# A change to a kernel

A Trainium2 kernel in raw Bass. Each change is traced through the code before it is run; then its result is given, and at the end why.

## The inputs

From the reference program:

~~~python
kernel_name = 'mk_flamingo_gated_d2_seqx_r8_b286d2'
~~~

The reference program's inputs, by name, type and shape:

~~~text
x: float32 [4, 256, 128]
ctx_512: float32 [4, 512, 64]
g_xattn: float32 [2]
g_ffn: float32 [2]
L0_xattn_Wk: float32 [128, 128]
L0_xattn_bk: float32 [128]
L0_xattn_Wq: float32 [128, 128]
L0_xattn_bq: float32 [128]
L0_xattn_Wv: float32 [128, 128]
L0_xattn_bv: float32 [128]
L0_xattn_Wck: float32 [64, 128]
L0_xattn_bck: float32 [128]
L0_xattn_Wcq: float32 [128, 128]
L0_xattn_bcq: float32 [128]
L0_xattn_Wcv: float32 [64, 128]
L0_xattn_bcv: float32 [128]
L0_xattn_Wp: float32 [128, 128]
L0_xattn_bp: float32 [128]
L0_ffn_gate_w: float32 [8, 128]
L0_ffn_wi_gate: float32 [8, 512, 128]
L0_ffn_wi_up: float32 [8, 512, 128]
L0_ffn_wo: float32 [8, 128, 512]
L1_xattn_Wq: float32 [128, 128]
L1_xattn_bq: float32 [128]
L1_xattn_Wk: float32 [64, 128]
L1_xattn_bk: float32 [128]
L1_xattn_Wv: float32 [64, 128]
L1_xattn_bv: float32 [128]
L1_ffn_Wg: float32 [8, 128]
L1_ffn_bg: float32 [8]
L1_ffn_w1: float32 [8, 256, 128]
L1_ffn_w2: float32 [8, 128, 128]
~~~

## The kernel

This version passes the check below. Parts that the changes do not touch are left out, as marked.

~~~python
from contextlib import ExitStack
import concourse.bass as bass
from concourse import mybir
F32 = mybir.dt.float32
BF16 = mybir.dt.bfloat16
U32 = mybir.dt.uint32
ALU = mybir.AluOpType
ACT = mybir.ActivationFunctionType
AX = mybir.AxisListType
P = 128
BANK = 512
EPS = 1e-5
# ... lines 13 to 17 left out
def flamingo_gated_kernel(nc, a, out):
    B, S, D = a["x"].shape
    SC, DC = a["ctx_512"].shape[1:]
    H = 16
    HD = D // H
    SCALE = float(HD) ** -0.5
    NT = B * S // P
    QT = S // P
    NC = B * SC // P
    CT = SC // P
    TOK = B * S
    E = a["L0_ffn_gate_w"].shape[0]
# ... lines 30 to 40 left out
    HA = HD + 1
    QUAD = 4
    ZW = 4 * (D + 1)
    NPT = 2 * 3 * QUAD
    P_BATCHES = 3
    S2_BANK, S2_RING = 4, 3
    ctx = ExitStack()
    with ctx:
        def sb(name, shape, dt=F32):
            return ctx.enter_context(nc.sbuf_tensor(name, shape, dt))
        def sem(name):
            return ctx.enter_context(nc.semaphore(name))
# ... lines 53 to 57 left out
        w_p = sb("w_p", [P, D])
# ... lines 59 to 66 left out
        b1_row = sb("b1_row", [1, D])
        b_col = sb("b_col", [P, 3])
        b1_col = sb("b1_col", [P, 1])
# ... lines 70 to 73 left out
        tanh_g = sb("tanh_g", [P, 4])
        gw_rows = sb("gw_rows", [E, 2, D])
        gw_t = sb("gw_t", [P, 2, E])
        ident = sb("ident", [P, P])
# ... lines 78 to 90 left out
        h_t = sb("h_t", [P, TOK])
# ... lines 92 to 98 left out
        v_aug = sb("v_aug", [P, NT + NC, H, HA])
# ... lines 100 to 102 left out
        p_slots = [x.rearrange("p (s n) -> p s n", n=BANK)[:, i, :]
# ... lines 104 to 108 left out
        ot_sb = sb("ot_sb", [P, BANK])
# ... lines 110 to 114 left out
        o_rec = sb("o_rec", [P, 2, 2 * QT, QUAD])
        o_n = sb("o_n", [P, 2, 2 * QT, QUAD, HD])
        y_sb, y_t = h_sb, h_t
# ... lines 118 to 171 left out
        psum = ctx.enter_context(nc.psum_tensor("psum", [P, 8 * BANK], F32))
        def bank(i, n=1):
            return psum[:, i * BANK:(i + n) * BANK]
# ... lines 175 to 179 left out
        in_late = sem("in_late")
# ... lines 181 to 198 left out
        s1_free = sem("s1_free")
        split_in = sem("split_in")
        mrow_in = [sem(f"mrow_in{n}") for n in range(2 * B)]
        s2_full = sem("s2_full")
        p_in = sem("p_in")
        masked = sem("masked")
        pv_done = sem("pv_done")
# ... lines 206 to 217 stand in the diff
        x3_in = sem("x3_in")
        x4_in = sem("x4_in")
        ht_full = [sem(f"ht_full{i}") for i in range(4)]
        ht_act = [sem(f"ht_act{i}") for i in range(4)]
        ht_dve = [sem(f"ht_dve{i}") for i in range(4)]
# ... lines 223 to 259 left out
        def linker(eng, s):
            count = [0]
            def link(ins):
                count[0] += 1
                ins.then_inc(s, 1)
                eng.wait_ge(s, count[0])
# ... lines 266 to 284 left out
        def units_of(part):
            first = PP * (part % 2)
            u = [("cross", part, t, pair) for t in range(QT) for pair in range(first, first + PP)]
            u += [("late", part, 1, g) for g in range(first // 2, (first + PP) // 2)]
            return u + [("early", part, 0, first // 4)]
        TURN_LAG = 2
        N1 = len(units_of(0))
        pass1 = []
        for n in range(NPART):
            u = units_of(n)
            if n:
                u.insert(TURN_LAG, ("turn", n - 1))
            pass1 += u
        pass1.append(("turn", NPART - 1))
        turn_at = {u[1]: i for i, u in enumerate(pass1) if u[0] == "turn"}
        split_after = {b: max(i for i, u in enumerate(pass1) if u[0] != "turn" and u[1] == b)
                       for b in range(NPART)}
        LEAD = N1 + 7
        def pass1_before(step):
            return min(len(pass1), LEAD + -(-step * (N1 + 1) // (3 * PP)))
        NHEAD = B * H
        def q_cols(kind):
            return kind * S
        def k_cols(kind):
            return kind * S
# ... lines 310 to 316 stand in the diff
            return [a["L0_ffn_wi_gate"][e].rearrange("(n f) d -> f n d", f=P),
                    a["L0_ffn_wi_up"][e].rearrange("(n f) d -> f n d", f=P),
                    a["L0_ffn_wo"][e].rearrange("d (n f) -> d n f", f=P)]
        block = ctx.enter_context(nc.Block())
        O_BANK = 7
        TAKE_AT = 0
# ... lines 323 to 327 left out
        N_IN_LATE = 11
        N_IN_WCK, N_IN_WQ, N_IN_W = 2, 6, 6
        UNITS1 = [(s, e) for s in range(NHT) for e in range(E)]
        CHOOSE_AFTER, WEIGH_AFTER = 2, 3
        HALF_AFTER = 1
# ... lines 333 to 340 stand in the diff
            for r in range(NPROD):
                yield every(qcat, b, r), parts[:, b, Q_PART[r], 0:QW]
        def lay_out_k(b, first, end):
            for r in range(NPROD):
                yield every(kcat, b, r)[:, :, first:end], parts[:, b, K_PART[r], QW + first:QW + end]
        SPLIT_DVE = 2
        def wait_laid(eng, b):
            eng.wait_ge(cat_in[b], 16 * 2 * NPROD)
            if b == 0:
                eng.wait_ge(self_in, 16 * NPROD)
        NG = NHEAD // QUAD
# ... lines 352 to 365 stand in the diff
            return 6 * (head // 2) + 2 * part + head % 2
        @block.sync
        def _(sp):
            x_in, c_in = a["x"].rearrange("b (t p) d -> p (b t) d", p=P), a["ctx_512"].rearrange("b (t p) d -> p (b t) d", p=P)
            sp.dma_start(x_sb[:, 0:QT, :], x_in[:, 0:QT, :]).then_inc(in_x[0], 16)
# ... lines 371 to 373 left out
            sp.dma_start(x_sb[:, QT:NT, :], x_in[:, QT:NT, :]).then_inc(in_x[1], 16)
# ... lines 375 to 387 left out
            for dst, src in lay_out_k(0, S, KW):
# ... lines 389 to 393 left out
            for dst, src in lay_out_k(0, 0, S):
                sp.dma_start(dst, src).then_inc(self_in, 16)
            count = [0]
            def load(dst, src):
                sp.dma_start(dst, src).then_inc(in_late, 16)
                count[0] += 1
            def load_late():
                load(w_p[:, :], a["L0_xattn_Wp"])
# ... lines 402 to 417 left out
            for n in range(NPART):
                sp.wait_ge(s1_free, turn_at[n] + 1)
# ... lines 420 to 431 left out
                if n in (2, 3):
                    for rows, w in zero_rows[n - 2:n - 1]:
                        n_each = rows.shape[0] * rows.shape[1] // P // w
                        sp.dma_start(rows.rearrange("r d -> (r d)").rearrange("(p m w) -> p m w", p=P, w=w),
                                     zeros[:, 0:w].unsqueeze(1).to_broadcast([P, n_each, w])).then_inc(zeroed, 16)
                if n == 4:
                    sp.wait_ge(s2_full, 3 * H * 2)
# ... lines 439 to 470 left out
        def _(pool):
# ... lines 472 to 483 left out
            def rstd_group(i, first, end):
                tiles = slice(first, end)
                pool.wait_ge(stats_in[i], end)
# ... lines 487 to 512 left out
            link(pool.tensor_scalar(rank_off[:, :], rank_off[:, :], CAPACITY - 0.5, float(TOK), ALU.is_ge, ALU.mult))
            const(pool.tensor_scalar(rank_off[:, :], rank_off[:, :], -1.0, None, ALU.add))
            for k in range(2):
                const(pool.memset(slot_base[:, k, :], float(k * CAPACITY - 1)))
            const(pool.memset(v_aug[:, :, :, HD:HA], 1.0))
# ... lines 518 to 526 left out
            def normalise(n):
                pool.wait_ge(rec_in, n + 1)
                link(pool.tensor_tensor(o_n[:, n % 2].rearrange("p k h d -> p (k h) d"),
                                        o_sb[:, n % 2].rearrange("p k h d -> p (k h) d")[:, :, 0:HD],
                                        o_rec[:, n % 2].rearrange("p k h -> p (k h)").unsqueeze(2)
                                        .to_broadcast([P, 2 * QT * QUAD, HD]), ALU.mult))
                b, at = n // (H // QUAD), n % (H // QUAD) * QUAD * HD
                pool.tensor_tensor(y_sb[:, QT * b:QT * (b + 1), at:at + QUAD * HD],
                                   o_n[:, n % 2, 0:QT].rearrange("p t h d -> p t (h d)"),
                                   o_n[:, n % 2, QT:2 * QT].rearrange("p t h d -> p t (h d)"),
                                   ALU.add).then_inc(y_in, 1)
            def add_bias():
                pool.wait_ge(in_late, 16 * N_IN_LATE)
                pool.wait_ge(tanh_in, 1)
                link(pool.tensor_scalar(bp_g[:, :], b_p[:, :], tanh_g[:, 0:1], None, ALU.mult))
                pool.tensor_tensor(x1_sb[:, :, :], x_sb[:, :, :], bp_g[:, :].unsqueeze(1).to_broadcast([P, NT, D]),
                                   ALU.add).then_inc(xb_in, 1)
            for head in range(NHEAD):
                if head == 5 * QUAD:
                    add_bias()
                pool.wait_ge(p_in, s2_place[unit_of(head, 0)] + 1)
# ... lines 548 to 576 stand in the diff
            for t in range(EARLY, NT):
                for k in range(2):
                    put(t, k)
            pool.wait_ge(back_in, 2)
# ... lines 581 to 591 left out
        def _(act):
            link = linker(act, act_step)
            count = [0]
            def load(dst, src):
                act.dma_start(dst, src).then_inc(in_w, 16)
                count[0] += 1
            act.dma_start(w_ck[0:DC, :], a["L0_xattn_Wck"]).then_inc(in_wck, 16)
            act.dma_start(w_ck[DC:DC + 1, :], a["L0_xattn_bck"].unsqueeze(0)).then_inc(in_wck, 16)
            for c, name in ((B_Q, "bq"), (B_CQ, "bcq"), (B_K, "bk")):
                act.dma_start(b_rows[c:c + 1, :], a["L0_xattn_" + name].unsqueeze(0)).then_inc(in_wq, 16)
# ... lines 602 to 606 left out
            for j, (kind, i) in enumerate(jobs):
                if j == job_at("k", 0) + 1:
                    load(w_v[:, :], a["L0_xattn_Wv"])
                    load(b_v[DC:DC + 1, :], a["L0_xattn_bv"].unsqueeze(0))
                    load(w_cv[0:DC, :], a["L0_xattn_Wcv"])
                    load(w_cv[DC:DC + 1, :], a["L0_xattn_bcv"].unsqueeze(0))
# ... lines 613 to 625 left out
                elif kind == "xt":
                    act.activation(h_t[:, i * S:(i + 1) * S], src[:, 0:S], ACT.Copy).then_inc(job_act, 1)
# ... lines 628 to 637 left out
                elif kind == "v":
                    act.activation(v_aug[:, QT * i:QT * (i + 1), :, 0:HD],
                                   src[:, 0:QT * D].rearrange("p (t h d) -> p t h d", t=QT, h=H),
                                   ACT.Copy).then_inc(job_act, 1)
                elif kind == "cv":
                    act.activation(v_aug[:, NT + CT * i:NT + CT * (i + 1), :, 0:HD],
                                   src.rearrange("p (t h d) -> p t h d", t=CT, h=H), ACT.Copy).then_inc(job_act, 1)
                else:
                    act.activation(dst[:, QW + S:XW], src[:, :], ACT.Copy).then_inc(job_act, 1)
# ... lines 647 to 650 left out
            act.activation(tanh_g[:, :], gates[:, :], ACT.Tanh).then_inc(tanh_in, 1)
            def take_values(n):
                act.wait_ge(pv_done, n + 1)
                if n >= 1:
                    act.wait_ge(o_full, n)
                act.activation(ot_sb[:, :], bank(O_BANK), ACT.Copy).then_inc(ot_in, 1)
            act.wait_ge(parts_in, B)
            parts_under = {}
            for i in range(N_P_PARTS):
                for n in range(i * 2 * BANK // (3 * XW), ((i + 1) * 2 * BANK - 1) // (3 * XW) + 1):
                    if n not in parts_under.values():
                        parts_under[NPT - N_P_PARTS + i] = n
            def take_sums(n):
                act.wait_ge(o_full, n + 1)
                if n >= 2:
                    act.wait_ge(y_in, n - 1)
                act.activation(o_sb[:, n % 2], s2_bank(ot_place[n]).rearrange("p (k h c) -> p k h c", k=2 * QT, h=QUAD)
                               [:, :, :, 0:HA], ACT.Copy).then_inc(p_in, 1)
            for u in range(3 * NHEAD):
                head, w = 2 * (u // 6) + u % 2, (S + P if u % 6 < 2 else BANK)
                if u in parts_under:
                    wait_laid(act, parts_under[u])
                act.wait_ge(s2_full, u + 1)
                if u >= NPT and u % (3 * QUAD) == 0:
                    act.wait_ge(pv_done, u // (3 * QUAD) - 1)
# ... lines 676 to 689 stand in the diff
            def weigh(layer):
                act.wait_ge(gap_in[layer], 2 - layer)
                act.activation(e_gap[:, :], gap[:, :], ACT.Exp).then_inc(e_gap_in[layer], 1)
            def take_weights(e, j):
# ... lines 694 to 747 left out
            for s in range(NHT):
                act.wait_ge(q1_full, s + 1)
                act.activation(q1_t[:, s, :], bank(4 + s), ACT.Identity,
                               bias=b1_col[:, :]).then_inc(q1_act, 1)
# ... lines 752 to 759 left out
        def _(dve):
# ... lines 761 to 774 left out
            def normalise(i, s, x):
                dve.wait_ge(rstd_in[i], s + 1)
                for t in range(*groups_of(i)[s]):
                    dve.tensor_scalar(h_sb[:, t, :], x[:, t, :], ln_mv[:, t, 0:1], ln_rstd[:, t:t + 1],
                                      ALU.subtract, ALU.mult).then_inc(h_in[i], 1)
# ... lines 780 to 790 left out
            def split(b, first, end, last):
                cols = slice(first, end)
                link(dve.tensor_copy(parts[:, b, 0, cols], qk[:, b, cols]))
                ins = dve.tensor_tensor(qk_r[:, b, cols], qk[:, b, cols], parts[:, b, 0, cols], ALU.subtract)
# ... lines 795 to 799 left out
                link(dve.tensor_copy(parts[:, b, 1, cols], qk_r[:, b, cols]))
                ins = dve.tensor_tensor(parts[:, b, 2, cols], qk_r[:, b, cols], parts[:, b, 1, cols], ALU.subtract)
                ins.then_inc(parts_in if last else early_in, 1)
            dve.wait_ge(job_act, taken_count(job_at("ck", 0)))
            split(0, QW + S, XW, False)
            statistics(0, 2, x_sb)
            normalise(0, 1, x_sb)
            dve.wait_ge(job_act, taken_count(job_at("q", 0)))
            split(0, 0, QW, False)
            normalise(0, 2, x_sb)
            dve.wait_ge(job_act, taken_count(job_at("k", 0)))
            split(0, QW, QW + S, True)
# ... lines 812 to 814 left out
            def split_max(n):
                dve.wait_ge(s1_free, split_after[n] + 1)
                whole = nmax[:, n % 2].rearrange("p t r q k -> p (t r) (q k)")
                part = [nmax_p[:, n % 2, :, i, :] for i in range(3)]
                link(dve.tensor_copy(part[0], whole))
                link(dve.tensor_tensor(nmax_r[:, :, :], whole, part[0], ALU.subtract))
                link(dve.tensor_copy(part[1], nmax_r[:, :, :]))
                dve.tensor_tensor(part[2], nmax_r[:, :, :], part[1], ALU.subtract).then_inc(split_in, 1)
            def divide(n):
                dve.wait_ge(p_in, ot_place[n] + 1)
# ... lines 825 to 836 stand in the diff
                if u[0] == "turn":
                    if u[1] >= 2:
                        dve.wait_ge(mrow_in[u[1] - 2], 16 * PAR)
                    dve.tensor_copy(nmax_t[:, u[1] % 2, :],
                                    src[0:2 * PAR * 3 * PP, 0:S // 2].bitcast(BF16)).then_inc(s1_free, 1)
                else:
# ... lines 843 to 846 left out
                    dve.tensor_reduce(dst[:, :, n * g:n * (g + 1)],
                                      src.rearrange("p (r q k) -> p r q k", r=PAR, q=n),
                                      AX.X, ALU.max, negate=True).then_inc(s1_free, 1)
                    if i == split_after[b]:
                        split_max(b)
                if i == 1:
                    wait_taken(dve, max(j for j in range(len(jobs)) if job_bank[j] == O_BANK))
# ... lines 854 to 867 stand in the diff
                dve.tensor_copy(h_t[:, BANK:TOK], bank(1)).then_inc(ht_dve[i], 1)
# ... lines 869 to 875 stand in the diff
                    link(dve.tensor_tensor(lg[:, tiles, :], src, b_g[:, :].unsqueeze(1).to_broadcast([P, n, E]), ALU.add))
                for t in range(first, end):
                    ins = dve.max(top[:, t, :], lg[:, t, :])
                link(ins)
                dve.tensor_tensor(gap[:, tiles], top[:, tiles, 1], top[:, tiles, 0], ALU.subtract).then_inc(gap_in[layer], 1)
                for t in range(first, end):
# ... lines 882 to 884 left out
                link(dve.tensor_tensor(pick[:, :, tiles, :],
                                       iota_e[:, :].unsqueeze(1).unsqueeze(1).to_broadcast([P, 2, n, E]),
                                       top_f[:, :, tiles].unsqueeze(3).to_broadcast([P, 2, n, E]), ALU.is_equal))
                if layer == 0:
                    dve.tensor_copy(pick_b[:, :, tiles, :], pick[:, :, tiles, :]).then_inc(pick_in, 1)
            def weigh(layer):
                dve.wait_ge(e_gap_in[layer], 1)
                link(dve.tensor_scalar(w_top[:, 1, :], e_gap[:, :], 1.0, None, ALU.add))
                link(dve.reciprocal(w_top[:, 0, :], w_top[:, 1, :]))
                link(dve.tensor_tensor(w_top[:, 1, :], w_top[:, 0, :], e_gap[:, :], ALU.mult))
            def combine():
                link(dve.tensor_tensor(pick[:, :, :, :].rearrange("p k t e -> p (k t) e"),
                                       pick[:, :, :, :].rearrange("p k t e -> p (k t) e"),
                                       w_top[:, :, :].rearrange("p k t -> p (k t)").unsqueeze(2)
                                       .to_broadcast([P, 2 * NT, E]), ALU.mult))
                link(dve.tensor_tensor(comb[:, :, :], pick[:, 0, :, :], pick[:, 1, :, :], ALU.add))
            def flat(x):
                return x[:, :, :].rearrange("p k t -> p (k t)")
            def route(group, first, end):
                n = end - first
                def of(x):
                    return x[:, :, first:end]
                link(dve.scalar_tensor_tensor(out=of(slot_base), in0=of(top_f), scalar=float(SLOTS),
                                              in1=of(slot_base), op0=ALU.mult, op1=ALU.add))
                dve.wait_ge(count_full, group + 1)
                link(dve.tensor_tensor(chosen[:, :, first:end, :],
                                       bank(COUNT_BANK[group])[:, 0:2 * n * E].rearrange("p (k t e) -> p k t e", k=2, t=n),
# ... lines 912 to 923 left out
            def ways_back():
                for e in range(E):
                    dve.wait_ge(xs_in[e], 16 * 2)
                for rows, tiles in ((slice(0, P), slice(0, 2)), (slice(0, ST_ROWS[2]), slice(2, NST))):
                    number = xs[rows, :, tiles, D]
# ... lines 929 to 933 left out
                    dve.tensor_copy(back_at[rows, :, tiles], f).then_inc(back_in, 1)
            def routed_experts():
# ... lines 936 to 939 left out
                for e in range(E):
                    for f in range(NF0):
# ... lines 942 to 945 left out
                        dve.tensor_tensor(hh[:, e % 2, f, 0:SLOTS], bank(3 + 2 * (i % 2))[:, 0:SLOTS],
                                          sg[:, i % 2, 0:SLOTS], ALU.mult).then_inc(hh_in[0], 1)
# ... lines 948 to 964 left out
            def dense_experts():
                def take_down(n):
# ... lines 967 to 970 left out
                    for t in range(TPH):
                        src, dst = bank(DN_BANK[n % 4])[:, t * P:(t + 1) * P], acc[:, s * TPH + t, :]
                        weight = comb[:, s * TPH + t, e:e + 1]
                        if e == 0:
                            ins = dve.tensor_scalar(dst, src, weight, None, ALU.mult)
                        else:
                            ins = dve.scalar_tensor_tensor(out=dst, in0=src, scalar=weight, in1=dst,
                                                           op0=ALU.mult, op1=ALU.add)
                    ins.then_inc(dn_taken[1], 1)
                    if e == E - 1:
# ... lines 981 to 983 left out
                        dve.scalar_tensor_tensor(out=x_sb[:, half, :].rearrange(whole),
                                                 in0=acc[:, half, :].rearrange(whole), scalar=tanh_g[:, 3:4],
                                                 in1=x1_sb[:, half, :].rearrange(whole),
                                                 op0=ALU.mult, op1=ALU.add).then_inc(x4_in, 1)
                for i in range(len(UNITS1)):
# ... lines 989 to 991 left out
                    dve.tensor_tensor(hh[:, i % 2, 0, :], bank(3 + 2 * (i % 2)), sg[:, i % 2, :],
                                      ALU.mult).then_inc(hh_in[1], 1)
                    if i == HALF_AFTER - 1:
                        normalise(3, 1, x1_sb)
# ... lines 996 to 999 left out
                    if i == WEIGH_AFTER:
                        weigh(1)
                        combine()
# ... lines 1003 to 1032 stand in the diff
            routed_experts()
            for s in range(NHT):
                normalise(2, s, x_sb)
            take_ht(2)
# ... lines 1037 to 1039 left out
            def add_values(t):
                dve.wait_ge(o1_full, t + 1)
                dve.scalar_tensor_tensor(out=x1_sb[:, t, :], in0=bank(4 + t % 2)[:, 0:D], scalar=s1_rec[:, t:t + 1],
                                         in1=x_sb[:, t, :], op0=ALU.mult, op1=ALU.add).then_inc(x3_in, 1)
# ... lines 1044 to 1047 left out
            for t in range(NT):
# ... lines 1049 to 1054 left out
                link(dve.reciprocal(s1_rec[:, t:t + 1], s1_sum[:, t:t + 1]))
                link(dve.tensor_tensor(s1_rec[:, t:t + 1], s1_rec[:, t:t + 1], tanh_g[:, 1:2], ALU.mult))
                if t >= 1:
                    add_values(t - 1)
                if t == NT - 2:
                    normalise(3, 0, x1_sb)
# ... lines 1061 to 1063 left out
        def _(pe):
            pe.wait_ge(consts, 1)
            def project(j):
# ... lines 1067 to 1114 left out
            def pass1_unit(i):
                u = pass1[i]
                if i >= 2:
                    pe.wait_ge(s1_free, i - 1)
# ... lines 1119 to 1127 left out
                kind, part, t, g = u
# ... lines 1129 to 1134 left out
                heads = {"cross": 1, "late": 2, "early": 4}[kind]
# ... lines 1136 to 1141 left out
                for n in range(heads):
                    for par in range(PAR):
                        half = slice(64 * par, 64 * par + 64)
                        q, k = qcat[half, b, heads * g + n], kcat[half, b, heads * g + n]
                        dst = bank(first + par)
                        if kind == "cross":
                            ins = pe.matmul(dst, q[:, S + t * P:S + (t + 1) * P], k[:, S:KW], start=True, stop=True)
                        elif kind == "late":
                            ins = pe.matmul(dst[:, n * S:(n + 1) * S], q[:, P:S], k[:, 0:S], start=False, stop=True,
# ... lines 1151 to 1155 left out
            def scores2(step):
                pair, part = step // 3, step % 3
                b, g = pair // PAIR, pair % PAIR
                place = s2_place[2 * step + 1]
                if place >= S2_RING:
                    pe.wait_ge(p_in, place - S2_RING + 1)
                if g % PP == 0 and part == 0:
                    pe.wait_ge(mrow_in[pair // PP], 16 * PAR)
                for c in range(2):
                    for par in range(PAR):
                        half = slice(64 * par, 64 * par + 64)
                        dst, q, k = s2_bank(s2_place[2 * step + par]), qcat[half, b, g], kcat[half, b, g]
                        if part > 0:
                            key = S + (2 * (part - 1) + c) * P
                            ins = pe.matmul(dst[:, c * S:(c + 1) * S], k[:, key:key + P], q[:, S:QW],
                                            start=True, stop=True)
                        elif c == 0:
                            ins = pe.matmul(dst[:, 0:S], k[:, 0:P], q[:, 0:S], start=True, stop=True)
                        else:
# ... lines 1175 to 1208 stand in the diff
            ROUNDS = 2 + CT
            wait_taken(pe, max(j for j in range(N_FIRST) if job_bank[j] < 4))
            done = 0
            while done < pass1_before(0):
# ... lines 1213 to 1215 left out
                if done < N_TO_MIX:
                    project(N_FIRST + done)
                done += 1
            for j in range(N_FIRST + done, len(jobs)):
                project(j)
            wait_taken(pe, len(jobs) - 1)
            def turn_rows(src, ready, full, place, first, end):
                for t in range(first, end):
                    ready(t)
# ... lines 1225 to 1243 stand in the diff
                pe.wait_ge(pick_in, group + 1)
                n = end - first
                dst = bank(COUNT_BANK[group])[:, 0:2 * n * E].rearrange("p (k t e) -> p k t e", k=2, t=n)
                pe.matmul(dst, upto_b[:, :], pick_b[:, :, first:end, :], start=True, stop=False, skip_group_check=True)
                for d in range(1, end):
                    skip = max(d - first, 0)
                    ins = pe.matmul(dst[:, :, skip:n, :], ones_b[:, 0:P], pick_b[:, :, first + skip - d:end - d, :],
                                    start=False, stop=(d == end - 1), skip_group_check=True)
                ins.then_inc(count_full, 1)
            def route_early(step):
# ... lines 1254 to 1292 stand in the diff
                    ins = pe.transpose(bank(s)[:, t * P:(t + 1) * P], h_sb[:, s * TPH + t, :], ident[:, :])
                ins.then_inc(ht_full[i], 1)
            def transpose_h(i):
                for s in range(NHT):
                    transpose_half(i, s)
# ... lines 1298 to 1304 stand in the diff
                k = 3 * e + j
                if j == 0:
                    pe.wait_ge(raw_in[e % NRAW], 48 * (e // NRAW + 1))
                if k >= 2:
                    pe.wait_ge(wt_in[0], k - 1)
                for f in range(NF0):
                    ins = pe.transpose(bank(k % 2)[:, f * P:(f + 1) * P], raw[:, e % NRAW, j, f, :], ident[:, :])
                ins.then_inc(tr_full[0], 1)
            def routed_experts():
                def transpose_rows(e):
# ... lines 1315 to 1317 left out
                    for t in range(NST):
                        m = ST_ROWS[t]
                        ins = pe.transpose(bank(7)[:, t * P:t * P + m], xs[0:m, e, t, 0:D], ident[0:m, 0:m])
# ... lines 1321 to 1352 left out
            def dense_experts():
# ... lines 1354 to 1363 left out
                for i, (s, e) in enumerate(UNITS1):
                    if e == 0:
                        pe.wait_ge([ht_act, ht_dve][s][3], 1)
# ... lines 1367 to 1370 left out
                    for m in range(2):
                        ins = pe.matmul(bank(2 + 2 * (i % 2) + m), w1_t[:, e, m, :],
                                        h_t[:, s * BANK:(s + 1) * BANK], start=True, stop=True)
                    ins.then_inc(gu_full[1], 1)
                    if i == HALF_AFTER:
                        transpose_half(3, 1)
                        router()
                    elif i == HALF_AFTER + 1:
                        for n in range(i):
                            go_down(n)
                    elif i > HALF_AFTER + 1:
# ... lines 1382 to 1388 stand in the diff
                if j >= 4:
                    pe.wait_ge(kv1_act, j - 3)
                dst = bank(KV1_BANK[j])
                if j < B:
# ... lines 1393 to 1399 left out
            count_rows(1, EARLY, NT)
# ... lines 1401 to 1405 left out
            for e in range(E):
                if e >= 2:
                    pe.wait_ge(wt_in[1], e - 1)
                for m in range(3):
                    ins = pe.transpose(bank(e % 2)[:, m * P:(m + 1) * P], raw1[:, e, m, :], ident[:, :])
# ... lines 1411 to 1414 left out
            for s in range(NHT):
                pe.wait_ge([ht_act, ht_dve][s][2], 1)
                pe.matmul(bank(4 + s), w1_q[:, :], h_t[:, s * BANK:(s + 1) * BANK],
                          start=True, stop=True).then_inc(q1_full, 1)
            def scores1(t):
# ... lines 1420 to 1422 left out
                b = t // QT
# ... lines 1424 to 1470 left out
~~~

## The check

Each version is built for the chip and then run in the instruction-level simulator with its race detector on. The run must end, and the outputs must be finite and agree with the reference within bounds. A version can fail by a data race, a semaphore race, a deadlock, NaN or inf, wrong values, a read of memory that it has not written, or a refusal by the build. The simulator fills memory that was never written with NaN and refuses most reads of bytes that still belong to an earlier tile. The race detector takes semaphore waits and drains, with what follows from them, as order. Queue order serves between TensorE's matmuls and transposes, except in the row-tile case below; on another engine it does not order a compute instruction's write after an earlier compute instruction's read, whatever the distance. It also counts as data races, when nothing orders them, two engines on one PSUM bank and 32-partition quadrant, reads included; two matmuls from different row tiles of one tiling mode into one bank and quadrant; and two Pool instructions in which different Q7 cores both read or both write the same 16 partitions, the cores being counted from each operand's start partition. A wait on an engine's compute instruction covers its earlier compute instructions. Most reads of SBUF or PSUM bytes last written under another tensor's name are refused, padding included.

## Change 1, to the kernel above

~~~diff
--- before.py
+++ after.py
@@ -206,12 +206,12 @@
         ot_in = sem("ot_in")
         o_full = sem("o_full")
         o_clear = sem("o_clear")
+        y_tail = sem("y_tail")
         rec_in = sem("rec_in")
         y_in = sem("y_in")
         xb_in = sem("xb_in")
         yt_full = sem("yt_full")
         yt_in = sem("yt_in")
-        gw_full = sem("gw_full")
         gw_in = sem("gw_in")
         proj_full = sem("proj_full")
         x1_in = sem("x1_in")
@@ -310,7 +310,7 @@
         NHT = TOK // BANK
         TPH = BANK // P
         EARLY = 3 * QT
-        EARLY_AT = dict(rows=84, project=86, turn=92, router=94, count=98)
+        EARLY_AT = dict(rows=81, project=83, turn=89, router=91, count=94)
         def groups_of(i):
             return {0: ((0, 2), (2, 4), (4, 8)), 1: ((0, EARLY), (EARLY, 8))}.get(i, ((0, 4), (4, 8)))
         def expert_weights(e):
@@ -333,8 +333,10 @@
         DN_BANK = [6, 7, 1, 0]
         def taken_after(i):
             return 0 if i < WEIGH_AFTER else min(i, 2 * (i - WEIGH_AFTER) + 1)
-        LG_BANK = [2, 0]
-        COUNT_BANK = [3, 7]
+        LG_BANK = [(1, 3), (0,)]
+        COUNT_BANK = [0, 7]
+        GW_AT = 2 * P
+        RSTD_AFTER, RSTD_PUT = 3 * H + 2 * QUAD - 1, 8
         def every(cat, b, r):
             return cat[r:P:GROUP, b]
         def lay_out_q(b):
@@ -352,14 +354,19 @@
         STEPS = 3 * QUAD // 2
         TURN_AT = 1
         ROUNDS_AT = ((), (0, 1), (2,), (3,), (4,), (5,))
+        TAIL = NG - 5
+        assert pass1_before(STEPS * (TAIL + 2)) == len(pass1)
+        TURN_BANK = 3
+        O_BANKS = (O_BANK, 2)
+        def o_bank(n):
+            return O_BANKS[max(n - TAIL, 0) % 2]
         s2_place, ot_place = {}, {}
         for step in range(STEPS * (NG + 1)):
             if step < STEPS * NG:
                 for par in range(PAR):
                     s2_place[2 * step + par] = len(s2_place) + len(ot_place)
-            if step % STEPS == TURN_AT and step >= 2 * STEPS:
+            if step % STEPS == TURN_AT and 2 * STEPS <= step < (TAIL + 2) * STEPS:
                 ot_place[step // STEPS - 2] = len(s2_place) + len(ot_place)
-        ot_place[NG - 1] = len(s2_place) + len(ot_place)
         def s2_bank(place):
             return bank(S2_BANK + place % S2_RING)
         def unit_of(head, part):
@@ -548,29 +555,19 @@
                 diag = p_slots[unit_of(head, 0) % NPT].rearrange("p (c q) -> p c q", q=P)[:, 0:3:2, :]
                 pool.affine_select(out=diag, in_=diag, pattern=[[0, 2], [1, P]], compare_op=ALU.is_ge, fill=0.0,
                                    base=0, channel_multiplier=-1).then_inc(masked, 1)
-                if head % QUAD == QUAD - 1 and 3 * QUAD <= head < 3 * H + 2 * QUAD - 1:
+                if head % QUAD == QUAD - 1 and 3 * QUAD <= head < (TAIL + 3) * QUAD:
                     normalise(head // QUAD - 3)
-                if head == 3 * H + 2 * QUAD - 1:
-                    normalise(NG - 6)
-                    normalise(NG - 5)
-                if head == 3 * H + 2 * QUAD + 1:
-                    normalise(NG - 4)
-                if head == 3 * H + 2 * QUAD + 3:
+                if head == RSTD_AFTER:
                     rstd_group(1, *groups_of(1)[0])
-                if head == 3 * H + 3 * QUAD + 1:
-                    normalise(NG - 3)
             def put(t, k):
                 pool.indirect_dma_start(out=rows_in[0:E * SLOTS, :],
                                         out_offset=bass.IndirectOffsetOnAxis(ap=put_at[:, k, t:t + 1], axis=0),
                                         in_=h_rows[:, t, :], in_offset=None, bounds_check=E * SLOTS - 1,
                                         oob_is_err=False).then_inc(put_out, 16)
-            normalise(NG - 2)
             pool.wait_ge(zeroed, 16 * N_ZERO)
             pool.wait_ge(put_in, 1)
             for i in range(2 * EARLY):
-                if i == 3:
-                    normalise(NG - 1)
-                if i == 7:
+                if i == RSTD_PUT:
                     rstd_group(1, *groups_of(1)[1])
                 put(i // 2, i % 2)
             pool.wait_ge(put_in, 2)
@@ -676,14 +673,10 @@
                 act.activation(p_slots[u % NPT][:, 0:w], s2_bank(s2_place[u])[:, 0:w], ACT.Exp,
                                scale=SCALE).then_inc(p_in, 1)
                 n, k = u // (3 * QUAD), u % (3 * QUAD)
-                if k == TAKE_AT and n >= 2:
+                if k == TAKE_AT and 2 <= n < TAIL + 2:
                     take_values(n - 2)
-                if k == 2 * TURN_AT + 1 and n >= 2:
+                if k == 2 * TURN_AT + 1 and 2 <= n < TAIL + 2:
                     take_sums(n - 2)
-            take_values(NG - 2)
-            take_sums(NG - 2)
-            take_values(NG - 1)
-            take_sums(NG - 1)
             def take_ht(i):
                 act.wait_ge(ht_full[i], 1)
                 act.activation(h_t[:, 0:BANK], bank(0), ACT.Copy).then_inc(ht_act[i], 1)
@@ -825,12 +818,10 @@
                 dve.reciprocal(o_rec[:, n % 2].rearrange("p k h -> p (k h)"),
                                o_sb[:, n % 2].rearrange("p k h d -> p (k h) d")[:, :, HD]).then_inc(rec_in, 1)
             sums_after = {}
-            for n in range(NHEAD // QUAD):
+            for n in range(TAIL):
                 at = pass1_before(STEPS * (n + 2) + TURN_AT) + 1
-                if at < len(pass1):
-                    sums_after.setdefault(at, []).append(n)
-            n_divided = sum(len(x) for x in sums_after.values())
-            assert n_divided == NG - 5
+                assert at < len(pass1)
+                sums_after.setdefault(at, []).append(n)
             for i, u in enumerate(pass1):
                 dve.wait_ge(s1_full, i + 1)
                 src = bank(2 * (i % 2), 2)
@@ -854,14 +845,30 @@
                     dve.memset(bank(O_BANK), 0.0).then_inc(o_clear, 1)
                 for n in sums_after.get(i, ()):
                     divide(n)
+            def take_values(n):
+                dve.wait_ge(pv_done, n + 1)
+                dve.wait_ge(o_full, n)
+                dve.tensor_copy(ot_sb[:, :], bank(o_bank(n))).then_inc(ot_in, 1)
+            def divide_last(n):
+                dve.wait_ge(o_full, n + 1)
+                dve.wait_ge(y_in, min(n - 1, TAIL))
+                turned = bank(TURN_BANK).rearrange("p (k h c) -> p k h c", k=2 * QT, h=QUAD)
+                link(dve.reciprocal(o_rec[:, n % 2], turned[:, :, :, HD]))
+                link(dve.tensor_tensor(o_n[:, n % 2], turned[:, :, :, 0:HD],
+                                       o_rec[:, n % 2].unsqueeze(3).to_broadcast([P, 2 * QT, QUAD, HD]), ALU.mult))
+                b, at = n // (H // QUAD), n % (H // QUAD) * QUAD * HD
+                dve.tensor_tensor(y_sb[:, QT * b:QT * (b + 1), at:at + QUAD * HD],
+                                  o_n[:, n % 2, 0:QT].rearrange("p t h d -> p t (h d)"),
+                                  o_n[:, n % 2, QT:2 * QT].rearrange("p t h d -> p t (h d)"),
+                                  ALU.add).then_inc(y_tail, 1)
             def take_rows_turned(dst, full, taken, pieces):
-                for n, (number, place, first, end) in enumerate(pieces):
+                for number, place, at, first, end in pieces:
                     dve.wait_ge(full, number)
-                    dve.tensor_copy(dst[:, first * P:end * P], bank(place)[:, 0:(end - first) * P]).then_inc(taken, 1)
-            def add_projected(number, place, first, end):
+                    dve.tensor_copy(dst[:, first * P:end * P], bank(place)[:, at:at + (end - first) * P]).then_inc(taken, 1)
+            def add_projected(number, place, at, first, end):
                 rows = x1_sb[:, first:end, :].rearrange("p t d -> p (t d)")
                 dve.wait_ge(proj_full, number)
-                dve.scalar_tensor_tensor(out=rows, in0=bank(place)[:, 0:(end - first) * P], scalar=tanh_g[:, 0:1], in1=rows,
+                dve.scalar_tensor_tensor(out=rows, in0=bank(place)[:, at:at + (end - first) * P], scalar=tanh_g[:, 0:1], in1=rows,
                                          op0=ALU.mult, op1=ALU.add).then_inc(x1_in, 1)
             def take_ht(i):
                 dve.wait_ge(ht_full[i], 2)
@@ -869,7 +876,7 @@
             def choose(layer, group=0, first=0, end=NT):
                 tiles, n = slice(first, end), end - first
                 dve.wait_ge(lg_full[layer], group + 1)
-                src = bank(LG_BANK[layer])[:, first * E:end * E].rearrange("p (t e) -> p t e", t=n)
+                src = bank(LG_BANK[layer][group])[:, first * E:end * E].rearrange("p (t e) -> p t e", t=n)
                 if layer == 0:
                     link(dve.tensor_copy(lg[:, tiles, :], src))
                 else:
@@ -1003,30 +1010,36 @@
                     for n in range(taken_after(i - 1), taken_after(i)):
                         take_down(n)
                 take_down(len(UNITS1) - 1)
-            divide(NG - 5)
-            take_rows_turned(y_t, yt_full, yt_in, ((1, 0, 0, 4), (2, 1, 4, EARLY)))
-            divide(NG - 4)
+            dve.wait_ge(s1_free, len(pass1))
+            dve.memset(bank(O_BANKS[1]), 0.0).then_inc(o_clear, 1)
+            take_values(TAIL)
+            divide_last(TAIL)
+            take_rows_turned(y_t, yt_full, yt_in, ((1, 0, 0, 0, 4), (2, 1, 0, 4, EARLY)))
+            dve.tensor_copy(gw_t[:, :, :], bank(1)[:, GW_AT:GW_AT + 2 * E].rearrange("p (l e) -> p l e", l=2))
+            dve.tensor_copy(b1_col[:, :], bank(1)[:, GW_AT + 2 * E:GW_AT + 2 * E + 1]).then_inc(gw_in, 1)
             dve.wait_ge(xb_in, 1)
-            add_projected(1, 2, 0, 4)
-            add_projected(2, 3, 4, EARLY)
-            dve.wait_ge(gw_full, 1)
-            dve.tensor_copy(gw_t[:, :, :], bank(3)[:, 2 * P:2 * P + 2 * E].rearrange("p (l e) -> p l e", l=2))
-            dve.tensor_copy(b1_col[:, :], bank(3)[:, 2 * P + 2 * E:2 * P + 2 * E + 1]).then_inc(gw_in, 1)
+            take_values(TAIL + 1)
+            add_projected(1, 0, 0, 0, 4)
+            add_projected(2, 1, 2 * P, 4, EARLY)
             dve.wait_ge(x1_in, 2)
             statistics(1, 0, x1_sb)
+            divide_last(TAIL + 1)
             normalise(1, 0, x1_sb)
-            divide(NG - 3)
-            take_rows_turned(h_t, ht_full[1], ht_dve[1], ((1, 0, 0, 4), (2, 1, 4, EARLY)))
+            take_values(TAIL + 2)
+            take_rows_turned(h_t, ht_full[1], ht_dve[1], ((1, 0, 0, 0, 4), (2, 1, 0, 4, EARLY)))
+            divide_last(TAIL + 2)
             choose(0, 0, 0, EARLY)
-            divide(NG - 2)
             route(0, 0, EARLY)
-            divide(NG - 1)
-            take_rows_turned(y_t, yt_full, yt_in, ((3, 0, EARLY, NT),))
-            add_projected(3, 1, EARLY, NT)
+            take_values(TAIL + 3)
+            divide_last(TAIL + 3)
+            take_values(TAIL + 4)
+            divide_last(TAIL + 4)
+            take_rows_turned(y_t, yt_full, yt_in, ((3, 0, 0, EARLY, NT),))
+            add_projected(3, 1, 0, EARLY, NT)
             dve.wait_ge(x1_in, 3)
             statistics(1, 1, x1_sb)
             normalise(1, 1, x1_sb)
-            take_rows_turned(h_t, ht_full[1], ht_dve[1], ((3, 0, EARLY, NT),))
+            take_rows_turned(h_t, ht_full[1], ht_dve[1], ((3, 0, 0, EARLY, NT),))
             choose(0, 1, EARLY, NT)
             route(1, EARLY, NT)
             weigh_routed()
@@ -1175,34 +1188,45 @@
                             ins = pe.matmul(dst[:, S:S + P], k[:, P:S], q[:, P:S], start=True, stop=True)
                         if c == 1:
                             ins.then_inc(s2_full, 1)
-            def values(n, r):
+            def values(n, r, heads=range(QUAD)):
+                part = 0 if r < 2 else 1 + (r - 2) // 2
                 if r == 0:
-                    if n >= 1:
+                    if n <= TAIL:
                         pe.wait_ge(ot_in, n)
                     else:
-                        pe.wait_ge(o_clear, 1)
-                    pe.wait_ge(masked, QUAD * (n + 1))
-                if r == 2:
+                        pe.wait_ge(ot_in, n - 1)
+                    pe.wait_ge(o_clear, 1 + int(n > TAIL))
+                    pe.wait_ge(masked, QUAD * n + heads[-1] + 1)
+                if n == NG - 1:
+                    pe.wait_ge(p_in, s2_place[unit_of(QUAD * n + heads[-1], part)] + 1)
+                elif r == 2:
                     pe.wait_ge(p_in, s2_place[3 * QUAD * (n + 1) - 1] + 1)
-                for j in range(QUAD):
+                for j in heads:
                     head = QUAD * n + j
                     b, h = head // H, head % H
+                    p = p_slots[unit_of(head, part) % NPT]
                     if r < 2:
-                        p = p_slots[unit_of(head, 0) % NPT][:, (0 if r == 0 else S):(S if r == 0 else S + P)]
+                        p = p[:, (0 if r == 0 else S):(S if r == 0 else S + P)]
                         cols, v = slice(r * P, S), QT * b + r
                     else:
                         c = r - 2
-                        p = p_slots[unit_of(head, 1 + c // 2) % NPT][:, (c % 2) * S:(c % 2 + 1) * S]
+                        p = p[:, (c % 2) * S:(c % 2 + 1) * S]
                         cols, v = slice(S, 2 * S), NT + CT * b + c
-                    ins = pe.matmul(bank(O_BANK)[32 * j:32 * j + HA, cols], v_aug[:, v, h, :], p,
+                    ins = pe.matmul(bank(o_bank(n))[32 * j:32 * j + HA, cols], v_aug[:, v, h, :], p,
                                     start=r in (0, 2), stop=r in (1, ROUNDS - 1), skip_group_check=True)
-                if r == ROUNDS - 1:
+                if r == ROUNDS - 1 and heads[-1] == QUAD - 1:
                     ins.then_inc(pv_done, 1)
             def turn_values(n):
                 pe.wait_ge(ot_in, n + 1)
-                if ot_place[n] >= S2_RING:
-                    pe.wait_ge(p_in, ot_place[n] - S2_RING + 1)
-                dst = s2_bank(ot_place[n])
+                if n < TAIL:
+                    if ot_place[n] >= S2_RING:
+                        pe.wait_ge(p_in, ot_place[n] - S2_RING + 1)
+                    dst = s2_bank(ot_place[n])
+                else:
+                    pe.wait_ge(s1_free, len(pass1))
+                    if n > TAIL:
+                        pe.wait_ge(y_tail, n - TAIL)
+                    dst = bank(TURN_BANK)
                 for k in range(2 * QT):
                     ins = pe.transpose(dst[:, k * P:(k + 1) * P], ot_sb[:, k * P:(k + 1) * P], ident[:, :])
                 ins.then_inc(o_full, 1)
@@ -1225,19 +1249,22 @@
                     ins = pe.transpose(bank(place)[:, (t - first) * P:(t - first + 1) * P], src[:, t, :], ident[:, :])
                 ins.then_inc(full, 1)
             def y_ready(t):
-                pe.wait_ge(y_in, H // QUAD * (t // QT + 1))
+                quads = H // QUAD * (t // QT + 1)
+                pe.wait_ge(y_in, min(quads, TAIL))
+                if quads > TAIL:
+                    pe.wait_ge(y_tail, quads - TAIL)
             def h_ready(t):
                 pe.wait_ge(h_in[1], t + 1)
-            def project_rows(number, place, first, end):
-                pe.wait_ge(yt_in, number)
+            def project_rows(taken, place, at, first, end):
+                pe.wait_ge(yt_in, taken)
                 for t in range(first, end):
-                    ins = pe.matmul(bank(place)[:, (t - first) * P:(t - first + 1) * P], y_t[:, t * P:(t + 1) * P], w_p[:, :],
+                    ins = pe.matmul(bank(place)[:, at + (t - first) * P:at + (t - first + 1) * P], y_t[:, t * P:(t + 1) * P], w_p[:, :],
                                     start=True, stop=True)
                 ins.then_inc(proj_full, 1)
-            def route_rows(taken, first, end):
+            def route_rows(taken, place, first, end):
                 pe.wait_ge(ht_dve[1], taken)
                 for t in range(first, end):
-                    ins = pe.matmul(bank(LG_BANK[0])[:, t * E:(t + 1) * E], h_t[:, t * P:(t + 1) * P], gw_t[:, 0, :],
+                    ins = pe.matmul(bank(place)[:, t * E:(t + 1) * E], h_t[:, t * P:(t + 1) * P], gw_t[:, 0, :],
                                     start=True, stop=True)
                 ins.then_inc(lg_full[0], 1)
             def count_rows(group, first, end):
@@ -1254,39 +1281,44 @@
                 if step == EARLY_AT["rows"]:
                     pe.wait_ge(s1_free, len(pass1))
                     turn_rows(y_sb, y_ready, yt_full, 0, 0, 4)
+                    pe.wait_ge(in_late, 16 * N_IN_LATE)
+                    for layer in range(2):
+                        pe.transpose(bank(1)[:, GW_AT + layer * E:GW_AT + (layer + 1) * E], gw_rows[:, layer, :],
+                                     ident[0:E, 0:E])
+                    pe.transpose(bank(1)[:, GW_AT + 2 * E:GW_AT + 2 * E + 1], b1_row[:, :], ident[0:1, 0:1])
                     turn_rows(y_sb, y_ready, yt_full, 1, 4, EARLY)
                 elif step == EARLY_AT["project"]:
-                    pe.wait_ge(in_late, 16 * N_IN_LATE)
-                    for layer in range(2):
-                        pe.transpose(bank(3)[:, 2 * P + layer * E:2 * P + (layer + 1) * E], gw_rows[:, layer, :], ident[0:E, 0:E])
-                    pe.transpose(bank(3)[:, 2 * P + 2 * E:2 * P + 2 * E + 1], b1_row[:, :], ident[0:1, 0:1]).then_inc(gw_full, 1)
-                    project_rows(1, 2, 0, 4)
-                    project_rows(2, 3, 4, EARLY)
+                    project_rows(1, 0, 0, 0, 4)
+                    pe.wait_ge(gw_in, 1)
+                    project_rows(2, 1, 2 * P, 4, EARLY)
                 elif step == EARLY_AT["turn"]:
                     turn_rows(h_sb, h_ready, ht_full[1], 0, 0, 4)
                     turn_rows(h_sb, h_ready, ht_full[1], 1, 4, EARLY)
                 elif step == EARLY_AT["router"]:
-                    pe.wait_ge(gw_in, 1)
-                    route_rows(2, 0, EARLY)
+                    route_rows(2, LG_BANK[0][0], 0, EARLY)
                 elif step == EARLY_AT["count"]:
                     count_rows(0, 0, EARLY)
-            for step in range(STEPS * (NG + 1)):
+            for step in range(STEPS * NG):
                 n, k = step // STEPS, step % STEPS
                 while done < pass1_before(step):
                     pass1_unit(done)
                     done += 1
-                if n < NG:
-                    scores2(step)
+                scores2(step)
                 if n >= 2 and k == TURN_AT:
                     turn_values(n - 2)
                 if n >= 1:
                     for r in ROUNDS_AT[k]:
                         values(n - 1, r)
                 route_early(step)
+            for r in range(ROUNDS):
+                values(NG - 1, r, range(0, 2))
+            turn_values(NG - 2)
+            for r in range(ROUNDS):
+                values(NG - 1, r, range(2, QUAD))
             turn_values(NG - 1)
-            pe.wait_ge(p_in, ot_place[NG - 1] + 1)
+            pe.wait_ge(p_in, len(s2_place) + len(ot_place))
             turn_rows(y_sb, y_ready, yt_full, 0, EARLY, NT)
-            project_rows(3, 1, EARLY, NT)
+            project_rows(3, 1, 0, EARLY, NT)
             def transpose_half(i, s):
                 for t in range(TPH):
                     pe.wait_ge(h_in[i], s * TPH + t + 1)
@@ -1298,7 +1330,7 @@
             def router():
                 for t in range(NT):
                     pe.wait_ge((ht_act if t < TPH else ht_dve)[3], 1)
-                    ins = pe.matmul(bank(LG_BANK[1])[:, t * E:(t + 1) * E], h_t[:, t * P:(t + 1) * P], gw_t[:, 1, :],
+                    ins = pe.matmul(bank(LG_BANK[1][0])[:, t * E:(t + 1) * E], h_t[:, t * P:(t + 1) * P], gw_t[:, 1, :],
                                     start=True, stop=True)
                 ins.then_inc(lg_full[1], 1)
             def transpose_weights(e, j):
@@ -1382,7 +1414,7 @@
                         go_down(i - 1)
                 go_down(len(UNITS1) - 1)
             turn_rows(h_sb, h_ready, ht_full[1], 0, EARLY, NT)
-            route_rows(3, EARLY, NT)
+            route_rows(3, LG_BANK[0][1], EARLY, NT)
             for j in range(3):
                 transpose_weights(0, j)
             def context(j):
~~~

### Trace

1. Hunks in diff order.
 - Semaphores: `y_tail` added, `gw_full` removed.
 - `EARLY_AT` moves to 81/83/89/91/94. `LG_BANK` becomes [(1,3),(0,)] and `COUNT_BANK` [0,7].
 - `TAIL`, `TURN_BANK`=3 and `O_BANKS`=(7,2) are new; `ot_place` is cut.
 - Pool drops `normalise` for the last groups and moves both `rstd_group` calls.
 - ACT drops the last values and sums.
 - DVE gains `take_values` and `divide_last`, column offsets, a second memset and a new order.
 - PE: `values` by heads, `turn_values` into bank 3, new readiness waits, gate transposes in bank 1, and a new tail.

2. Constants. NHT=2 gives TOK=1024, NT=8. EARLY=6 matches QT=2, S=256, B=4. H=16, HD=8, HA=9, CT=4, NHEAD=64, NG=16, STEPS=6, TAIL=11. With PP=4 and NPART=8, N1=8+2+1=11, len(pass1)=96 and LEAD=18, so `pass1_before(step)`=min(96,18+step). At step 78 this is 96, so the first assert holds. `at` is 6n+32; for n=10 it is 92<96, so the second assert holds.

3. Does `p_in` still count right? Turn places exist for steps 13..73, that is 11 groups. ACT makes 192 exps and, under `2 <= n < TAIL + 2`, 11 `take_sums`: 203 in all. The tail waits `len(s2_place) + len(ot_place)`=192+11=203. Each sum still falls after the exp with k=3, where its place was assigned. The counts agree.

4. `ot_in` has two producers. ACT gives 1..11. DVE's first `take_values(11)` waits `o_full` 11, and PE's turn 10 had waited `ot_in` 11. All ACT increments therefore precede the first DVE one, and no wait can be met by the wrong one. `y_tail` and both `o_clear` increments come from DVE alone.

5. O banks. n=11 uses bank 7, n=12 bank 2, n=13 bank 7, n=14 bank 2, n=15 bank 7. n=11 waits `ot_in` 11 (group 10 taken). n=12 waits `o_clear` 2, whose memset follows `s1_free` 96, so all score reads of bank 2 are over. n=13 waits `ot_in` 12, n=14 waits 13, n=15 waits 14: each says the same bank's previous values are taken. The memset gives the rows between 32j+9 and 32j+32 finite zeros before the full 128-partition transpose. Who writes bank 2 under the tensor name? The same `psum` tensor.

6. The split last group: heads 0,1 run all rounds, then heads 2,3. Can a `start` clear another head's bits? The Trainium skill (PSUM page) limits the clear to bank × written quadrant. Head j lives in quadrant j, and each head keeps order 0,1 then 2..5 over disjoint columns. `masked` is 62 then 64; `p_in` is waited per part for the later head, covering the earlier one. `pv_done` 16 rides the final matmul.

7. Bank 3. Turn 11 waits `s1_free` 96; turn n waits `y_tail` n-11, so the previous `divide_last` has finished its PSUM reads. `divide_last` reads PSUM once per instruction plus an SBUF operand, legal for VectorE. Shapes are [P,4,4] and [P,4,4,8], matching `o_rec` and `o_n`.

8. Reuse of `o_n` and `o_rec` on DVE, where queue order does not protect a write after a read. n=11 waits `y_in` 10 (Pool group 9 done); n=12 waits 11 (Pool group 10 done). n=13 waits `o_full` 14, which follows `y_tail` 2. n=15 waits `o_full` 16, after `y_tail` 4. Reads inside one group are linked. `ot_sb` is overwritten only after `o_full` n.

9. Banks 0 and 1. Step 81 puts y tiles 0..3 in bank 0, gate rows in bank 1 columns 256 up, and y tiles 4,5 in bank 1 columns 0..255. `yt_full` 2 covers the earlier gate transposes, so removing `gw_full` costs no order. Projection 1 into bank 0 waits `yt_in` 1. Projection 2 into bank 1 columns 256..511 waits `gw_in` 1, after every DVE read of the bank. `h_ready` comes after both `add_projected`. Router output in bank 1 waits `ht_dve[1]` 2; count in bank 0 waits `pick_in` 1. Late y rows in bank 0 wait `y_tail` 5, after DVE's `route(0)` consumed the count.

10. `y_sb` aliases `h_sb`. Tiles 4,5 take Pool groups 8..10 and DVE group 11; `y_ready` asks `y_in` 11 and `y_tail` 1. `normalise(1,0)` overwrites tiles 0..5 after `yt_full` 2. Groups 12..15 write tiles 6,7, untouched by it; their second normalise follows `yt_full` 3.

11. Deadlock, start of the tail. Step 79: turn 11 needs DVE's take of 11, which needs `pv_done` 12 from step 77. Step 81 needs `y_in` 11, given by Pool at head 55, unit 163, issued by `scores2(81)` just before. `divide_last(11)` needs `o_full` 12 from step 79. Pool then blocks at head 55 on `stats_in[1]` 6. Does this starve PE? `masked` 56 was already given. Step 83 supplies `pv_done` 13 and both projections, DVE makes the statistics, Pool continues. Step 85 needs only `masked` 56.

12. Middle and end. Step 85: turn 12 needs DVE's take of 12, `pv_done` 13. Step 89 gives `pv_done` 14, then wants normalised rows, ready without a later PE step. DVE takes 13 and the turned rows, then waits `o_full` 14. Step 91 turns 13, then runs round 0 of group 14 with `masked` 60 (head 59, unit 175, step 87), then routes. Step 94 gets `pick_in` 1. DVE takes 14 after step 95; turn 14 follows heads 0,1 of group 15, which need `ot_in` 14. ACT at u=180 needs `pv_done` 14, from step 89. Pool's second `rstd_group` at i=8 waits on statistics that do not depend on the puts. No cycle.

13. After the tail, late logits move from bank 2 to bank 3, read by `choose(0, 1, ...)`. They are written after `ht_dve[1]` 3, hence after `divide_last(15)`. Could `context(j)` write bank 3 before that read, ahead of `count_rows(1, ...)` and its `pick_in` wait? `KV1_BANK` and the calls are in left-out lines, so this stays undecided. The weight transposes use banks 0 and 1, both already drained. The late count in bank 7 follows `take_values(15)`.

14. Forecast: no printed line yields a fault. The riskiest new access is the alternate value bank 2, closed by `pe.wait_ge(o_clear, 1 + int(n > TAIL))` and `pe.wait_ge(ot_in, n - 1)`. The bank 3 logits against hidden context matmuls remain the main residual risk, as a data race.

Verdict before the run: it passes the check (chance of passing: 70 in 100).

### Result

The version passed the check. It also gave the right result on a Trainium2 chip.

## Why change 1 passed

A near version failed with a data race:

~~~text
PsumBankConflict: PSUM bank conflict (core 0): DVE READ(psum) and the earlier PE WRITE(psum) both use PSUM bank 1, partitions 0-31, and nothing orders them: the earlier instruction is PE instruction #1184 and engine DVE is only synchronized with PE instructions through #1181.
Prior Instruction I-4037 :  PE Matmult out=[dt.float32@psum_set+528:[[4096, 128], [1, 1]]] in=[dt.float32@ident_set:[[128, 1], [1, 1]], dt.float32@b1_row_set:[[128, 1], [1, 128]]] start_tensor_calc=True stop_tensor_calc=True is_transpose=True tile_size=(32, 128) tile_position=(0, 0)  update:S[gw_full]++1
[cut]
~~~

From that version to this one:

~~~diff
--- before.py
+++ after.py
@@ -213,5 +213,4 @@
         yt_full = sem("yt_full")
         yt_in = sem("yt_in")
-        gw_full = sem("gw_full")
         gw_in = sem("gw_in")
         proj_full = sem("proj_full")
@@ -337,4 +336,5 @@
         LG_BANK = [(1, 3), (0,)]
         COUNT_BANK = [0, 7]
+        GW_AT = 2 * P
         RSTD_AFTER, RSTD_PUT = 3 * H + 2 * QUAD - 1, 8
         def every(cat, b, r):
@@ -1016,4 +1016,6 @@
             divide_last(TAIL)
             take_rows_turned(y_t, yt_full, yt_in, ((1, 0, 0, 0, 4), (2, 1, 0, 4, EARLY)))
+            dve.tensor_copy(gw_t[:, :, :], bank(1)[:, GW_AT:GW_AT + 2 * E].rearrange("p (l e) -> p l e", l=2))
+            dve.tensor_copy(b1_col[:, :], bank(1)[:, GW_AT + 2 * E:GW_AT + 2 * E + 1]).then_inc(gw_in, 1)
             dve.wait_ge(xb_in, 1)
             take_values(TAIL + 1)
@@ -1023,7 +1025,4 @@
             statistics(1, 0, x1_sb)
             divide_last(TAIL + 1)
-            dve.wait_ge(gw_full, 1)
-            dve.tensor_copy(gw_t[:, :, :], bank(1)[:, 0:2 * E].rearrange("p (l e) -> p l e", l=2))
-            dve.tensor_copy(b1_col[:, :], bank(1)[:, 2 * E:2 * E + 1]).then_inc(gw_in, 1)
             normalise(1, 0, x1_sb)
             take_values(TAIL + 2)
@@ -1283,17 +1282,18 @@
                     pe.wait_ge(s1_free, len(pass1))
                     turn_rows(y_sb, y_ready, yt_full, 0, 0, 4)
+                    pe.wait_ge(in_late, 16 * N_IN_LATE)
+                    for layer in range(2):
+                        pe.transpose(bank(1)[:, GW_AT + layer * E:GW_AT + (layer + 1) * E], gw_rows[:, layer, :],
+                                     ident[0:E, 0:E])
+                    pe.transpose(bank(1)[:, GW_AT + 2 * E:GW_AT + 2 * E + 1], b1_row[:, :], ident[0:1, 0:1])
                     turn_rows(y_sb, y_ready, yt_full, 1, 4, EARLY)
                 elif step == EARLY_AT["project"]:
-                    pe.wait_ge(in_late, 16 * N_IN_LATE)
                     project_rows(1, 0, 0, 0, 4)
+                    pe.wait_ge(gw_in, 1)
                     project_rows(2, 1, 2 * P, 4, EARLY)
-                    for layer in range(2):
-                        pe.transpose(bank(1)[:, layer * E:(layer + 1) * E], gw_rows[:, layer, :], ident[0:E, 0:E])
-                    pe.transpose(bank(1)[:, 2 * E:2 * E + 1], b1_row[:, :], ident[0:1, 0:1]).then_inc(gw_full, 1)
                 elif step == EARLY_AT["turn"]:
                     turn_rows(h_sb, h_ready, ht_full[1], 0, 0, 4)
                     turn_rows(h_sb, h_ready, ht_full[1], 1, 4, EARLY)
                 elif step == EARLY_AT["router"]:
-                    pe.wait_ge(gw_in, 1)
                     route_rows(2, LG_BANK[0][0], 0, EARLY)
                 elif step == EARLY_AT["count"]:
~~~

Bank 1 is the tightest place: at steps 81 and 83 it holds turned rows, gate transposes and projection 2, all read by DVE. The checker counts any unordered overlap of two engines on one bank and quadrant, disjoint columns included.

The near version issued the gate transposes after `project_rows(2, 1, 2 * P, 4, EARLY)`. DVE's `proj_full` wait covered PE's instructions only through that projection. PE #1184 is the `b1_row` transpose with `S[gw_full]++1`; DVE is synchronised only through #1181, and three transposes follow a projection ending there. The unnamed DVE read is likely `add_projected(2, 1, 2 * P, 4, EARLY)`, which ran before `dve.wait_ge(gw_full, 1)`.

Here the transposes precede `turn_rows(y_sb, y_ready, yt_full, 1, 4, EARLY)`, so `yt_full` 2 covers all bank 1 writes before DVE reads them. DVE copies rows, gates and bias, then raises `gw_in`. PE does `pe.wait_ge(gw_in, 1)` before projection 2 writes the bank, and nothing more goes there until the normalised rows are ready. The rule is the checker's and the message's; the Trainium skill's PSUM page says the same of the chip.

The trace in hindsight. The forecast was right. Step 9 decided it: `yt_full` 2 covers the gate transposes and `gw_in` 1 holds projection 2 back. Step 14 ranked bank 2 as riskiest, but the near run broke in bank 1.

Step 7 is false in "reads PSUM once per instruction plus an SBUF operand": that describes only the first `tensor_tensor`; `reciprocal` has one PSUM input, and the last add reads SBUF only. The legality finding stands.

The counts 203, 96, unit 163 and unit 175 recount correctly. Step 2's PP=4 and NPART=8 rest on left-out lines but fit the removed `n_divided == NG - 5`. Step 13 left `context(j)` and `KV1_BANK` open; the pass settles that no conflict was detected there, and the chip gave the right result.

To carry over. When transposes or projections are packed into one PSUM bank, check that the reader's semaphore covers every earlier write to that bank and that the next write waits for the bank's last read, even where columns differ.
